# A change to a kernel

A Trainium2 kernel in raw Bass. Each change is traced through the code before it is run; then its result is given, and at the end why.

## The inputs

From the reference program:

~~~python
kernel_name = 'mk_decoder_postln_d4_seqx_r4_c4b520'
~~~

The reference program's inputs, by name, type and shape:

~~~text
x: float32 [8, 256, 256]
ctx_1024: float32 [8, 77, 256]
L0_attn_qkv_w: float32 [256, 768]
L0_attn_qkv_b: float32 [768]
L0_attn_w1_write: float32 [256, 64]
L0_attn_w2_write: float32 [256, 64]
L0_attn_w1_read: float32 [256, 64]
L0_attn_w2_read: float32 [256, 64]
L0_attn_kv_geo_w: float32 [256, 512]
L0_attn_out_w: float32 [256, 256]
L0_attn_out_b: float32 [256]
L0_attn_kv_gate: float32 []
L0_attn_mem_scale: float32 [16]
L0_attn_decay_logits: float32 [16]
L0_xattn_ln1_w: float32 [256]
L0_xattn_ln1_b: float32 [256]
L0_xattn_ln2_w: float32 [256]
L0_xattn_ln2_b: float32 [256]
L0_xattn_Wq: float32 [256, 1024]
L0_xattn_Wkv: float32 [256, 2048]
L0_xattn_Wo: float32 [1024, 256]
L0_ffn_router_w: float32 [256, 8]
L0_ffn_w1: float32 [8, 256, 256]
L0_ffn_w2: float32 [8, 256, 256]
L0_ffn_shared_gate_up: float32 [256, 512]
L0_ffn_shared_down: float32 [256, 256]
L0_ffn_shared_gate_w: float32 [256, 1]
L1_attn_Wq: float32 [256, 256]
L1_attn_bq: float32 [256]
L1_attn_Wk: float32 [256, 256]
L1_attn_bk: float32 [256]
L1_attn_Wv: float32 [256, 256]
L1_attn_bv: float32 [256]
L1_xattn_ln1_g: float32 [256]
L1_xattn_ln1_b: float32 [256]
L1_xattn_ln2_g: float32 [256]
L1_xattn_ln2_b: float32 [256]
L1_xattn_Wq: float32 [256, 1024]
L1_xattn_Wkv: float32 [256, 2048]
L1_xattn_Wo: float32 [1024, 256]
L1_ffn_expert_sel: float32 [16, 256]
L1_ffn_keys: float32 [16, 256, 64]
L1_ffn_values: float32 [16, 64, 256]
L1_ffn_route_scale: float32 [1]
L2_attn_Wq_w: float32 [256, 256]
L2_attn_Wq_b: float32 [256]
L2_attn_Wk_w: float32 [256, 256]
L2_attn_Wk_b: float32 [256]
L2_attn_Wv_w: float32 [256, 256]
L2_attn_Wv_b: float32 [256]
L2_attn_Wo_w: float32 [256, 256]
L2_attn_Wo_b: float32 [256]
L2_xattn_Wq: float32 [256, 256]
L2_xattn_bq: float32 [256]
L2_xattn_Wk: float32 [256, 256]
L2_xattn_bk: float32 [256]
L2_xattn_Wv: float32 [256, 256]
L2_xattn_bv: float32 [256]
L2_xattn_Wp: float32 [256, 256]
L2_xattn_bp: float32 [256]
L2_ffn_rhs: float32 [256, 256]
L3_attn_W_in: float32 [1024, 256]
L3_attn_b_in: float32 [1024]
L3_attn_W_gate: float32 [512, 256]
L3_attn_b_gate: float32 [512]
L3_attn_W_out: float32 [256, 512]
L3_attn_b_out: float32 [256]
L3_attn_A_log: float32 [512, 16]
L3_attn_B_mat: float32 [512, 16]
L3_attn_C_mat: float32 [512, 16]
L3_attn_D_vec: float32 [512]
L3_xattn_Wq: float32 [256, 256]
L3_xattn_bq: float32 [256]
L3_xattn_Wk: float32 [256, 256]
L3_xattn_bk: float32 [256]
L3_xattn_Wv: float32 [256, 256]
L3_xattn_bv: float32 [256]
L3_xattn_Wo: float32 [256, 256]
L3_xattn_bo: float32 [256]
L3_ffn_gate_w: float32 [256, 8]
L3_ffn_w1: float32 [8, 256, 1024]
L3_ffn_w2: float32 [8, 1024, 256]
~~~

## The kernel

This version passes the check below. Parts that the changes do not touch are left out, as marked.

~~~python
from collections import namedtuple
from contextlib import ExitStack
import numpy as np
import concourse.bass as bass
from concourse import mybir
F32 = mybir.dt.float32
BF16 = mybir.dt.bfloat16
I32 = mybir.dt.int32
U32 = mybir.dt.uint32
ALU = mybir.AluOpType
ACT = mybir.ActivationFunctionType
AX = mybir.AxisListType
P = 128
B = 8
T = 256
D = 256
C = D // P
TT = T // P
N = B * T
H = 16
# ... lines 21 to 23 left out
CTX = 77
EPS = 1e-5
MASKED = -1e30
BANK = 512
# ... lines 28 to 31 left out
XD = 64
XI = H * XD
# ... lines 34 to 47 left out
    at, out = 0, {}
# ... lines 49 to 78 left out
    at, n = table[name]
    v = image[:, at:at + n]
    return v.rearrange("p (c n) -> p c n", c=chunks) if chunks else v
def tail_dve(nc, S, dve, meanwhile=None):
# ... lines 83 to 86 left out
        last = nc.vector.bn_aggr(S.mv[:, tt, :], S.bst[:, tt, :])
# ... lines 88 to 95 left out
        last = nc.vector.tensor_scalar(S.yn[:, tt, :], S.ysb[:, tt, :], S.mv[:, tt, 0:1], S.rstd[:, tt:tt + 1],
                                       ALU.subtract, ALU.mult)
# ... lines 98 to 119 left out
def tail_act(nc, S, act, slot, b):
# ... lines 121 to 123 left out
    nc.scalar.activation(S.x_t[:, :, bass.ds(b * T, T)],
                         S.O[:, slot, :].rearrange("p (c t) -> p c t", c=C), ACT.Copy).then_inc(S.o_free[slot], 1)
def pool_residual(nc, S, pool, b, bias=None):
# ... lines 127 to 135 left out
def dve_output(nc, S, dve, slot, meanwhile=None):
# ... lines 137 to 161 left out
def settle(engine, mark, total):
    engine.wait_ge(mark, total)
    engine.sem_inc(mark, -total)
def context_keys(nc, S, k, t):
    wk = part(S.arena[k % 2], PACK[k], "wk", C)
    for at, n in ((0, BANK), (BANK, B * CTX - BANK)):
# ... lines 168 to 171 left out
def cross16(nc, S, k, scale, first):
    W, TB, M = S.arena[k % 2], PACK[k], S.marks
    used = sum(n for _, n in TB.values())
    NK = B * CTX
    with ExitStack() as ctx:
        def sb(name, shape, dt=F32):
            return ctx.enter_context(nc.sbuf_tensor(f"{name}_{k}", shape, dt))
        v2 = W[:, used:used + B * H * 32].rearrange("p (b h m) -> p b h m", b=B, h=H)
# ... lines 180 to 186 left out
        attn_t = sb("attn_t", [P, 2, C, T])
# ... lines 188 to 217 left out
        def _(pe):
# ... lines 219 to 228 left out
            def values(pair):
                if pair >= 2:
                    pe.wait_ge(M.v_sb, pair - 1)
# ... lines 232 to 236 left out
                last.then_inc(M.v_full, 1)
# ... lines 238 to 276 left out
            def product(b, t):
                pe.wait_ge(M.exp_done, 2 * b + t + 1)
                if t == 0:
                    if b == 0:
                        pe.wait_ge(M.v_sb, B // 2)
# ... lines 282 to 365 left out
        def _(act):
            bk_even, bk_odd = part(W, TB, "bk_even"), part(W, TB, "bk_odd")
            even, odd = part(S.const, CONST, "even"), part(S.const, CONST, "odd")
            def queries(b):
                act.wait_ge(M.q_full, b + 1)
                for t in range(C):
                    last = nc.scalar.activation(q_pad[:, b % 3, 2 * t, :], S_q[:, t * T:(t + 1) * T], ACT.Identity,
                                                bias=bq_s[:, t:t + 1], scale=scale)
                last.then_inc(M.q_sb, 1)
            def exps(b, t):
                act.wait_ge(M.st_full, 2 * b + t + 1)
                nc.scalar.activation(prob_t[0:CTX, t, :, :, :].rearrange("p j s q -> p (j s q)"),
                                     S.R[0:CTX, :, :].rearrange("p a n -> p (a n)"), ACT.Exp).then_inc(M.exp_done, 1)
            def maxima(b):
                act.wait_ge(M.neg_full, b + 1)
                nc.scalar.activation(neg_t[:], S_q[0:H, 0:T], ACT.Copy).then_inc(M.neg_sb, 1)
# ... lines 382 to 387 left out
            for t in range(C):
                act.wait_ge(M.k_full, t + 1)
                nc.scalar.activation(k_nat[:, t, :], S.R[:, t, 0:NK], ACT.Identity, bias=bk_odd[:, t:t + 1], scale=odd).then_inc(M.k_sb, 1)
# ... lines 391 to 413 left out
        def _(dve):
# ... lines 415 to 446 left out
            nc.vector.tensor_scalar(bq_s[:], part(W, TB, "bq"), scale, None, ALU.mult).then_inc(M.setup, 1)
# ... lines 448 to 452 left out
            def values(pair):
                dve.wait_ge(M.v_full, pair + 1)
                for s in range(2):
                    heads = S.O[0:CTX, pair % 2, :].rearrange("p (b g m) -> p b g m", b=2, m=32)[:, :, :, 16 * s:16 * s + 16]
                    bias = bv[0:CTX, :].rearrange("p (g m) -> p g m", m=32)[:, :, 16 * s:16 * s + 16]
                    for i in range(2):
                        last = nc.vector.tensor_tensor(v2[0:CTX, 2 * pair + i, s:H:2, 16 * s:16 * s + 16], heads[:, i, :, :], bias, ALU.add)
                last.then_inc(M.v_sb, 1)
# ... lines 461 to 506 left out
def causal16(nc, S, k, scale):
    W, TB, M = S.arena[k % 2], PACK[k], S.marks
    used = sum(n for _, n in TB.values())
    with ExitStack() as ctx:
# ... lines 511 to 515 left out
        v2 = sb("v2", [P, 2, TT, H, 32])
# ... lines 517 to 520 left out
        attn_t = sb("attn_t", [P, 2, C, T])
# ... lines 522 to 558 left out
        def _(pe):
# ... lines 560 to 577 left out
            def values(b):
# ... lines 579 to 584 left out
                last.then_inc(M.v_full, 1)
# ... lines 586 to 609 left out
            def maxima_transposed(b):
# ... lines 611 to 613 left out
                else:
                    pe.wait_ge(M.v_sb, b + 1)
# ... lines 616 to 638 left out
            def product(b, t, kt):
                if kt == 0:
                    pe.wait_ge(M.exp_done, 3 * b + t + 1)
                    if t == 0:
                        pe.wait_ge(M.v_sb, b + 1)
# ... lines 644 to 658 left out
            def output(b):
# ... lines 660 to 663 left out
                if b + 3 < B:
                    pe.wait_ge(M.v_sb, b + 4)
# ... lines 666 to 670 left out
            def transposed(b):
                pe.wait_ge(M.yn_ready, b + 1)
                if b + 4 < B:
                    pe.wait_ge(M.v_sb, b + 5)
# ... lines 675 to 751 left out
        def _(act):
            bk_even, bk_odd = part(W, TB, "bk_even"), part(W, TB, "bk_odd")
            even, odd = part(S.const, CONST, "even"), part(S.const, CONST, "odd")
            def keys(b):
# ... lines 756 to 760 left out
                for t in range(C):
                    last = nc.scalar.activation(k_pad[:, b % 3, 2 * t, :], S_q[:, t * T:(t + 1) * T], ACT.Identity,
                                                bias=bk_even[:, t:t + 1], scale=even)
                last.then_inc(M.k_sb, 1)
            def queries(b):
                act.wait_ge(M.q_full, b + 1)
                for t in range(C):
                    last = nc.scalar.activation(q_pad[:, b % 3, 2 * t, :], S_q[:, t * T:(t + 1) * T], ACT.Identity,
                                                bias=bq_s[:, t:t + 1], scale=scale)
# ... lines 770 to 773 left out
            def maxima(b):
                act.wait_ge(M.neg_full, b + 1)
                nc.scalar.activation(neg_t[:], S_y[0:H, 0:T], ACT.Copy).then_inc(M.neg_sb, 1)
# ... lines 777 to 807 left out
        def _(dve):
# ... lines 809 to 816 left out
            def values(b):
                dve.wait_ge(M.v_full, b + 1)
# ... lines 819 to 824 left out
                last.then_inc(M.v_sb, 1)
# ... lines 826 to 851 left out
            nc.vector.tensor_scalar(bq_s[:], part(W, TB, "bq"), scale, None, ALU.mult).then_inc(M.setup, 1)
# ... lines 853 to 899 left out
def block16(nc, S, k, scale):
    W, TB, M = S.arena[k % 2], PACK[k], S.marks
    used = sum(n for _, n in TB.values())
    with ExitStack() as ctx:
# ... lines 904 to 908 left out
        v2 = sb("v2", [P, 3, TT, H, 32])
# ... lines 910 to 913 left out
        attn_t = sb("attn_t", [P, 2, C, T])
# ... lines 915 to 942 left out
        def _(pe):
# ... lines 944 to 959 left out
            def values(b):
# ... lines 961 to 966 left out
                last.then_inc(M.v_full, 1)
# ... lines 968 to 998 left out
            def maxima_transposed(b):
# ... lines 1000 to 1004 left out
                else:
                    pe.wait_ge(M.v_sb, b + 1)
# ... lines 1007 to 1009 left out
            def product(b):
                pe.wait_ge(M.exp_done, b + 1)
                pe.wait_ge(M.v_sb, b + 1)
# ... lines 1013 to 1033 left out
            def output(b):
                pe.wait_ge(M.attn_ready, b + 1)
                if b + 3 < B:
                    pe.wait_ge(M.v_sb, b + 4)
# ... lines 1038 to 1098 left out
        def _(act):
            bk_even, bk_odd = part(W, TB, "bk_even"), part(W, TB, "bk_odd")
            even, odd = part(S.const, CONST, "even"), part(S.const, CONST, "odd")
            def keys(b):
# ... lines 1103 to 1107 left out
                for t in range(C):
                    last = nc.scalar.activation(k_pad[:, b % 3, 2 * t, :], S_q[:, t * T:(t + 1) * T], ACT.Identity,
                                                bias=bk_even[:, t:t + 1], scale=even)
                last.then_inc(M.k_sb, 1)
            def queries(b):
                act.wait_ge(M.q_full, b + 1)
                for t in range(C):
                    last = nc.scalar.activation(q_pad[:, b % 3, 2 * t, :], S_q[:, t * T:(t + 1) * T], ACT.Identity,
                                                bias=bq_s[:, t:t + 1], scale=scale)
# ... lines 1117 to 1121 left out
            def maxima(b):
                act.wait_ge(M.neg_full, b + 1)
                nc.scalar.activation(neg_t[:], S_y[0:H, 0:T], ACT.Copy).then_inc(M.neg_sb, 1)
# ... lines 1125 to 1149 left out
        def _(dve):
# ... lines 1151 to 1158 left out
            def values(b):
                dve.wait_ge(M.v_full, b + 1)
# ... lines 1161 to 1166 left out
                last.then_inc(M.v_sb, 1)
# ... lines 1168 to 1195 left out
            nc.vector.tensor_scalar(bq_s[:], part(W, TB, "bq"), scale, None, ALU.mult).then_inc(M.setup, 1)
# ... lines 1197 to 1230 left out
def geometry16(nc, S, k, scale):
    W, TB, M = S.arena[k % 2], PACK[k], S.marks
    spare = S.arena[(k + 1) % 2]
# ... lines 1234 to 1237 left out
        at = [(i, name) for i in range(-AHEAD, B + 4) for name, of in jobs.items() if 0 <= i + of < B]
# ... lines 1239 to 1242 left out
    with ExitStack() as ctx:
        def sb(name, shape, dt=F32):
            return ctx.enter_context(nc.sbuf_tensor(f"{name}_{k}", shape, dt))
        v2 = W[:, used:used + 4 * TT * H * 32].rearrange("p (b t h m) -> p b t h m", b=4, t=TT, h=H)
# ... lines 1247 to 1260 left out
        met = scratch(RT * T).rearrange("p (j t) -> p j t", j=RT)
# ... lines 1262 to 1272 left out
        attn_t = sb("attn_t", [P, 2, C, T])
# ... lines 1274 to 1312 left out
        def _(pe):
# ... lines 1314 to 1452 left out
            def product(b, t, kt):
                if kt == 0:
                    pe.wait_ge(M.exp_done, 3 * b + t + 1)
                    if t == 0:
                        pe.wait_ge(M.v_sb, b + 1)
# ... lines 1458 to 1553 left out
            settle(pe, M.v_sb, B)
# ... lines 1555 to 1565 left out
        def _(act):
# ... lines 1567 to 1574 left out
            def line_parts(i, w, tt):
                if (i, f"l{'wr'[w]}{tt}") in line_at:
                    line_full()
                    nc.scalar.activation(lines[:, tt, w, :], S_q[:, 0:384], ACT.Copy).then_inc(M.qb_done, 1)
            def geometric(i, tt):
                if tt == 0 and (i, "ng0") in mixed_at:
                    mixed_full()
                    nc.scalar.activation(geo[:, 0, :, :].rearrange("p a n -> p (a n)"), S_y, ACT.Copy).then_inc(M.yb_done, 1)
                if tt == 1 and (i, "ng1") in line_at:
                    line_full()
                    nc.scalar.activation(geo[:, 1, :, :].rearrange("p a n -> p (a n)"), S_q, ACT.Copy).then_inc(M.qb_done, 1)
            def memory(i):
                if (i, "mem") in mixed_at:
                    mixed_full()
                    nc.scalar.activation(gate.rearrange("p t h -> p (t h)"), S_y[:, 0:TT * H], ACT.Exp, scale=-1.0).then_inc(M.yb_done, 1)
            def keys(i):
                if (i, "kt") in mixed_at:
# ... lines 1592 to 1595 left out
                    for t in range(C):
                        nc.scalar.activation(k_nat[:, t, :], S_y[:, t * T:(t + 1) * T], ACT.Identity, bias=even, scale=odd)
                    for t in range(C):
                        last = nc.scalar.activation(k_pad[:, b % 3, 2 * t, :], S_y[:, t * T:(t + 1) * T], ACT.Identity, bias=odd, scale=even)
                    last.then_inc(M.yb_done, 1)
                    act.drain().then_inc(M.k_sb, 1)
            def queries(i):
                if (i, "q") in line_at:
                    line_full()
                    for t in range(C):
                        last = nc.scalar.activation(q_pad[:, (i + 1) % 3, 2 * t, :], S_q[:, t * T:(t + 1) * T], ACT.Identity,
                                                    bias=bq_s[:, t:t + 1], scale=scale)
# ... lines 1608 to 1612 left out
            def maxima(b):
                mixed_full()
                nc.scalar.activation(neg_t[:], S_y[0:H, 0:T], ACT.Copy).then_inc(M.yb_done, 1)
                act.drain().then_inc(M.neg_sb, 1)
            def transposed(b):
                mixed_full()
                y = S_y if b < B - 1 else S_q
                nc.scalar.activation(S.x_t[:, :, b * T:(b + 1) * T], y.rearrange("p (c t) -> p c t", c=C), ACT.Copy)\
                    .then_inc(M.yb_done, 1)
            act.wait_ge(S.weights_ready[k], 16)
            nc.scalar.activation(lam[:], part(W, TB, "decay"), ACT.Exp, scale=-1.0)
            nc.scalar.activation(lam_rows[:], part(W, TB, "decay_rows"), ACT.Exp, scale=-1.0).then_inc(M.lam_exp, 1)
# ... lines 1625 to 1650 left out
        def _(dve):
# ... lines 1652 to 1684 left out
            def gated(b):
# ... lines 1686 to 1697 left out
                for s in range(2):
                    for tt in range(TT):
                        last = nc.vector.tensor_tensor(
                            v2[:, b % 4, tt, s:H:2, 16 * s:16 * s + 16],
                            kv[:, tt, 1, :].rearrange("p (g m) -> p g m", m=32)[:, :, 16 * s:16 * s + 16],
                            geo[:, tt, 1, :].rearrange("p (g m) -> p g m", m=32)[:, :, 16 * s:16 * s + 16], ALU.add)
                last.then_inc(M.v_sb, 1)
# ... lines 1705 to 1712 left out
            def quotient(b):
# ... lines 1714 to 1716 left out
                nc.vector.tensor_tensor(attn_t[:, b % 2, :, :].rearrange("p c t -> p (c t)"), S_num, rec[:], ALU.mult)\
# ... lines 1718 to 1739 left out
            nc.vector.tensor_scalar(bq_s[:], part(W, TB, "bq"), scale, None, ALU.mult).then_inc(M.setup, 1)
            nc.vector.memset(ones2[:], 0.0)
            nc.vector.memset(v2, 0.0)
# ... lines 1743 to 1789 left out
        def _(pool):
# ... lines 1791 to 1810 left out
            for i in range(-AHEAD, B + 3):
# ... lines 1812 to 1816 left out
                    nc.gpsimd.tensor_tensor(rstd[:, b % 2, :], rstd[:, b % 2, :], part(S.const, CONST, "neg_half")[:, 0:TT], ALU.pow)\
                        .then_inc(M.rstd_ready, 1)
                if i + 2 < B:
                    features(i + 2)
                if 0 <= b and b + 2 < B:
# ... lines 1822 to 1843 stand in the diff
        if b < 0:
            return 0
        at = PERCEIVER_JOBS.index(name)
        return job_at[b, at // 3, at % 3] + 1
    with ExitStack() as ctx:
        def sb(name, shape, dt=F32):
            return ctx.enter_context(nc.sbuf_tensor(f"{name}_{k}", shape, dt))
        q_t = [spare[:, 0:HP * T].rearrange("p (h t) -> p h t", h=HP), sb("q_t", [P, HP, T])[:]]
        at = HP * T
        k_t = [spare[:, at:at + HP * XK].rearrange("p (h n) -> p h n", h=HP), sb("k_t", [P, HP, XK])[:]]
        at += HP * XK
        v = [spare[:, at:at + 3 * XI].rearrange("p (c n) -> p c n", c=3), sb("v", [P, 3, XI])[:]]
        at += 3 * XI
# ... lines 1857 to 1862 stand in the diff
        keys_in = sb("keys_in", [P, 2, C, XK])
        prob = sb("prob", [P, 2, 2, XK])
        prob_t = sb("prob_t", [P, 2, 2, 3, T])
        neg_max = sb("neg_max", [P, 2, 2])
        den = sb("den", [P, 2, 2])
        rec = sb("rec", [P, 2, 2])
        attn_t = sb("attn_t", [P, 2, HP, T])
        lst = sb("lst", [P, TT, 6])
# ... lines 1871 to 1882 stand in the diff
        def _(pe):
            wq, wkv, wo = part(W, TB, "wq", C), part(W, TB, "wkv", C), part(W, TB, "wo", XI // P)
            def job(name, b, bank):
                keys = keys_in[:, b % 2, :, :]
                i = int(name[1:]) if name[1:].isdigit() else 0
                if name == "lat":
                    pe.wait_ge(M.lat_ready, b + 1)
                    for tt in range(TT):
                        for c in range(C):
                            last = nc.tensor.transpose(bank[:, (c * TT + tt) * P:(c * TT + tt + 1) * P], lat[:, tt, c * P:(c + 1) * P], S.ident)
                elif name[0] == "q":
                    for h in range(2):
                        for c in range(C):
# ... lines 1896 to 1903 stand in the diff
                elif name[0] == "v":
                    kc, n, first = KC[i // 2]
# ... lines 1906 to 1911 stand in the diff
                    n = LC[i][1]
                    for c in range(C):
                        last = nc.tensor.transpose(bank[:, c * P:c * P + n], ctx_n[0:n, i, c * P:(c + 1) * P], S.ident[0:n, 0:n])
                elif name[0] == "o":
                    pe.wait_ge(M.attn_ready, HP * (b + 1))
                    for c in range(HP):
                        last = nc.tensor.matmul(bank[:, 0:D], attn_t[:, b % 2, c, i * P:(i + 1) * P], wo[:, c, :],
                                                start=(c == 0), stop=(c == HP - 1))
                else:
                    pe.wait_ge(M.yn_ready, b + 1)
                    for c in range(C):
# ... lines 1923 to 1929 stand in the diff
                    n = job_at[b, hp, slot]
                    if n >= 1:
                        pe.wait_ge(M.x_done, n)
                    job(name, of, S_x)
            def scores(g):
                b, u = g // U, g % U
                hp, qt = u // TT, u % TT
                if u == 0:
                    if b == 0:
                        pe.wait_ge(M.first_done, len(FIRST))
                    else:
                        pe.wait_ge(M.x_done, jobs_until(b - 1, "k7"))
# ... lines 1942 to 1954 left out
                        last = nc.tensor.transpose(S.T[0:n, i, kc * P:(kc + 1) * P], prob[:, g % 2, i, first:first + n], S.ident)
                last.then_inc(M.t_full, 1)
            def product(m):
                b, hp = m // HP, m % HP
                pe.wait_ge(M.pt_dve, 2 * m + 2)
# ... lines 1960 to 1969 stand in the diff
                                                prob_t[0:n, m % 2, i, kc, :], start=(kc == 0), stop=(kc == len(KC) - 1), skip_group_check=True)
# ... lines 1971 to 1979 stand in the diff
                job(name, 0, S.O[:, n % 2, :])
            for m in range(B * HP + 1):
                b, hp = m // HP, m % HP
                if m < B * HP:
# ... lines 1984 to 1988 left out
                if m < B * HP:
                    transposes(2 * m)
                beside(b, hp, 1)
                if m < B * HP:
                    transposes(2 * m + 1)
                beside(b, hp, 2)
            for hp in range(1, HP):
                for slot in range(3):
                    if list(jobs(B, hp))[slot] in (("o0", B - 1), ("tail", B - 1)):
# ... lines 1998 to 2000 left out
            settle(pe, M.first_done, len(FIRST))
            settle(pe, M.cnt_sb, 1)
            if contexts:
                settle(pe, M.cn_ready, 1)
            settle(pe, M.x_done, len(steady))
            settle(pe, M.lat_ready, B)
            settle(pe, M.pt_dve, B * U)
            settle(pe, M.pt_act, B * U)
            settle(pe, M.rec_ready, B * U)
# ... lines 2010 to 2015 stand in the diff
            done = [0]
            ctx_w, ctx_b, lat_w, lat_b = (part(W, TB, name) for name in ("ctx_w", "ctx_b", "lat_w", "lat_b"))
            def context(b):
                for c in range(C):
                    last = nc.scalar.activation(keys_in[:, b % 2, c, 0:CTX], S.ctx_hat[:, c, b * CTX:(b + 1) * CTX], ACT.Identity,
                                                bias=ctx_b[:, c:c + 1], scale=ctx_w[:, c:c + 1])
                return last
            def job(name, b, bank, mark):
                i = int(name[1:]) if name[1:].isdigit() else 0
                if name == "lat" and b >= 1:
                    context(b)
                done[0] += 1
                act.wait_ge(M.xa_full, done[0])
                if name == "lat":
                    for c in range(C):
                        last = nc.scalar.activation(keys_in[:, b % 2, c, CTX:XK], bank[:, c * T:(c + 1) * T], ACT.Identity,
                                                    bias=lat_b[:, c:c + 1], scale=lat_w[:, c:c + 1])
                elif name[0] == "q":
                    last = nc.scalar.activation(q_t[b % 2][:, 2 * i:2 * i + 2, :].rearrange("p h t -> p (h t)"), bank, ACT.Copy, scale=XD ** -0.5)
# ... lines 2035 to 2040 stand in the diff
                                                bank[:, 0:2 * P].rearrange("p (c t) -> p c t", c=C)[:, :, 0:n], ACT.Copy)
                else:
                    last = nc.scalar.activation(S.x_t[:, :, b * T:(b + 1) * T], bank.rearrange("p (c t) -> p c t", c=C), ACT.Copy)
                last.then_inc(mark, 1)
            def beside(b, hp, slot):
                if (b, hp, slot) in job_at:
                    name, of = list(jobs(b, hp))[slot]
                    if name[0] in ACT_JOBS:
                        job(name, of, S_x, M.x_done)
            def exps(g):
                act.wait_ge(M.max_done, g + 1)
                for i in range(2):
                    last = nc.scalar.activation(prob[:, g % 2, i, :], S.R[:, g % 2, i * BANK:i * BANK + XK], ACT.Exp,
                                                bias=neg_max[:, g % 2, i:i + 1], accum_out=den[:, g % 2, i:i + 1])
                last.then_inc(M.exp_done, 1)
            def evacuate(g):
                m, qt = g // TT, g % TT
                act.wait_ge(M.t_full, g + 1)
                nc.scalar.activation(prob_t[:, m % 2, 1, :, qt * P:(qt + 1) * P],
# ... lines 2060 to 2069 stand in the diff
                if m < B * HP:
                    exps(2 * m)
                    exps(2 * m + 1)
                beside(b, hp, 0)
                if m < B * HP:
                    evacuate(2 * m)
                beside(b, hp, 1)
                if m < B * HP:
                    evacuate(2 * m + 1)
                beside(b, hp, 2)
            for hp in range(1, HP):
                for slot in range(3):
                    beside(B, hp, slot)
            settle(act, M.xa_full, done[0])
            settle(act, M.max_done, B * U)
        @block.vector
        def _(dve):
            done = [0]
            def job(name, b, bank, mark):
                i = int(name[1:]) if name[1:].isdigit() else 0
                done[0] += 1
                dve.wait_ge(M.xd_full, done[0])
                if name[0] == "k":
                    nc.vector.tensor_copy(k_t[b % 2][:, i, :], bank[:, 0:XK]).then_inc(mark, 1)
                else:
                    nc.vector.tensor_tensor(S.ysb[:, i, :], bank[:, 0:D], S.x_nat[:, b * TT + i, :], ALU.add).then_inc(mark, 1)
                    dve.drain()
                    nc.vector.bn_stats(S.bst[:, i, :], S.ysb[:, i, :])
                    if i == TT - 1:
                        dve.drain()
                        for tt in range(TT):
                            last = nc.vector.bn_aggr(S.mv[:, tt, :], S.bst[:, tt, :])
                        last.then_inc(M.ln_stat, 1)
            def beside(b, hp, slot):
                if (b, hp, slot) in job_at:
                    name, of = list(jobs(b, hp))[slot]
                    if name[0] not in ACT_JOBS:
                        job(name, of, S_x, M.x_done)
# ... lines 2108 to 2122 left out
            def attended(m):
                b, hp = m // HP, m % HP
                dve.wait_ge(M.o_full, m + 1)
                nc.vector.tensor_copy(attn_t[:, b % 2, hp, :], S_o[:, 0:T]).then_inc(M.attn_ready, 1)
                if m == HP * (B - 1) - 1:
# ... lines 2128 to 2135 left out
            def latents(b):
                dve.wait_ge(M.lat_rstd, b + 1)
                for tt in range(TT):
                    last = nc.vector.tensor_scalar(lat[:, tt, :], S.x_nat[:, b * TT + tt, :], lmv[:, tt, 0:1], lrs[:, tt:tt + 1],
# ... lines 2140 to 2151 left out
            if contexts:
                nc.vector.memset(cmv[:], 1.0)
                dve.wait_ge(M.c_in, 16 * len(LC))
                for t, n in LC:
                    nc.vector.bn_stats(cst[0:n, t, :], ctx_n[0:n, t, :])
                dve.drain()
                for t, n in LC:
                    last = nc.vector.bn_aggr(cmv[0:n, t, :], cst[0:n, t, :])
                last.then_inc(M.c_stat, 1)
            latent_statistics(1)
            if contexts:
                dve.wait_ge(M.c_rstd, 1)
                for t, n in LC:
                    last = nc.vector.tensor_scalar(ctx_n[0:n, t, :], ctx_n[0:n, t, :], cmv[0:n, t, 0:1], crs[0:n, t:t + 1],
                                                   ALU.subtract, ALU.mult)
                last.then_inc(M.cn_ready, 1)
            for n, name in enumerate(FIRST):
                if name[0] == "k":
                    job(name, 0, S.O[:, n % 2, :], M.first_done)
            dve.wait_ge(M.first_done, 1)
            latents(1)
            for m in range(B * HP + 1):
                b, hp = m // HP, m % HP
                if m < B * HP:
                    maxima(2 * m)
                    maxima(2 * m + 1)
                if m >= 1:
                    attended(m - 1)
                if m < B * HP:
# ... lines 2181 to 2183 left out
                if m < B * HP:
                    evacuate(2 * m)
                beside(b, hp, 1)
                if m < B * HP:
# ... lines 2188 to 2199 left out
            if contexts:
                settle(dve, M.c_in, 16 * len(LC))
                settle(dve, M.c_rstd, 1)
            settle(dve, M.xd_full, done[0])
            settle(dve, M.s_full, B * U)
            settle(dve, M.o_full, B * HP)
# ... lines 2206 to 2208 left out
        def _(pool):
# ... lines 2210 to 2221 left out
            if contexts:
# ... lines 2223 to 2225 left out
                nc.gpsimd.tensor_tensor(crs[:], crs[:], neg_half[:, 0:len(LC)], ALU.pow).then_inc(M.c_rstd, 1)
            latent_rstd(1)
            for m in range(B * HP):
                b, hp = m // HP, m % HP
# ... lines 2230 to 2234 left out
            if contexts:
# ... lines 2236 to 2250 left out
        last = nc.tensor.transpose(S.O[:, 0, i * P:(i + 1) * P], logits_t[:, i * P:(i + 1) * P], S.ident)
    last.then_inc(S.q_full, 1)
def act_logits(nc, S, act, logits_t):
    act.wait_ge(S.logits_full, 1)
    act.sem_inc(S.logits_full, -1)
    nc.scalar.activation(logits_t[:], S.T[:, 0, :], ACT.Copy).then_inc(S.logits_sb, 1)
# ... lines 2257 to 2260 left out
def dve_top(nc, S, dve, gate, prob, top, index, index_f, pick, n, experts):
# ... lines 2262 to 2265 left out
    for tt in range(NT):
        nc.vector.max_index(index[:, tt, :], top[:, tt, :], prob[:, tt, :])
    dve.drain()
    nc.vector.tensor_copy(index_f[:], index[:])
# ... lines 2270 to 2286 left out
def moe_silu(nc, S, k):
    W, TB = S.arena[k % 2], PACK[k]
# ... lines 2289 to 2296 left out
    w1_at, w2_at = TB["w1"][0], TB["w2"][0]
    plane = W[:, 0:J * D].rearrange("p (j t d) -> p j t d", j=K2, t=NT)
    with ExitStack() as ctx:
# ... lines 2300 to 2305 left out
        index = sb("index", [P, NT, 8], U32)
# ... lines 2307 to 2350 left out
        def _(sp):
# ... lines 2352 to 2360 left out
            for mark, n in ((G.x_rows, 16), (G.picked, 1), (G.counted, 1), (G.placed, 4), (G.tabled, 1), (G.rows_known, 1),
                            (G.experts_known, 1), (G.xt_full, NS), (G.xt_sb, NS), (G.hid_full, NS), (G.hid_sb, NS), (G.ht_full, NS),
                            (G.ht_sb, NS), (G.out_full, NS), (G.ye_sb, NS)):
                sp.sem_inc(mark, -n)
            settle(sp, G.past_all, 4)
            for mark, n in ((G.sh_gate_full, B), (G.sh_up_full, B), (G.sh_gate_sb, B), (G.sh_up_sb, B), (G.sh_prod, B), (G.sh_out_full, B),
                            (G.sh_scaled, EARLY), (G.sh_added, B), (G.weighed, 4), (G.joined, 4), (G.stat, 4), (G.rstd_ready, 4),
                            (G.normed, 4), (G.xt_new, B), (G.xt_done, B)):
                sp.sem_inc(mark, -n)
# ... lines 2370 to 2372 left out
        def _(pe):
# ... lines 2374 to 2390 left out
            def sh_out(b):
# ... lines 2392 to 2394 left out
                elif b > EARLY:
# ... lines 2396 to 2433 left out
            def rows_in(t):
# ... lines 2435 to 2437 left out
                elif t == 1:
# ... lines 2439 to 2505 left out
        def _(act):
# ... lines 2507 to 2517 left out
            def sh_up(b):
                act.wait_ge(G.sh_up_full, b + 1)
                nc.scalar.activation(up[:], S.R[:, 1, 0:FC * T], ACT.Copy).then_inc(G.sh_up_sb, 1)
            def sh_out(b):
# ... lines 2522 to 2525 left out
                for tt in range(TT):
                    last = nc.scalar.activation(scaled[:, tt, :], S.T[:, 1, tt * D:(tt + 1) * D], ACT.Copy,
                                                scale=shared_gate[:, b * TT + tt:b * TT + tt + 1])
# ... lines 2529 to 2794 left out
def moe_relu(nc, S, k):
    W, TB, M = S.arena[k % 2], PACK[k], S.marks
# ... lines 2797 to 2799 left out
    with ExitStack() as ctx:
# ... lines 2801 to 2804 left out
        index = sb("index", [P, NT, 8], U32)
# ... lines 2806 to 2901 left out
        def _(act):
# ... lines 2903 to 2905 left out
            nc.scalar.activation(prob[:], prob[:], ACT.Exp, scale=-1.0).then_inc(S.p_ready, 1)
            for j, bank in enumerate(banks):
                act.wait_ge(M.k_full, j + 1)
                nc.scalar.activation(gate_t[:, j * BANK:(j + 1) * BANK], bank[0:64, :], ACT.Copy).then_inc(M.k_sb, 1)
            settle(act, M.k_full, len(banks))
            def spread(b, half):
# ... lines 2912 to 2914 left out
                nc.scalar.activation(gates[:, half, :, :], S.T[:], ACT.Copy).then_inc(M.kg_ready, 1)
# ... lines 2916 to 3020 left out
def int8_product(nc, S, k):
    W, TB, M = S.arena[k % 2], PACK[k], S.marks
    with ExitStack() as ctx:
# ... lines 3024 to 3096 left out
        def _(act):
            def rows(b):
# ... lines 3099 to 3101 left out
                nc.scalar.activation(rows_q[:, b % 2, :, :].rearrange("p c t -> p (c t)"), S.T[:, b % 2, :], ACT.Identity,
                                     bias=unround[:, 0:1]).then_inc(M.rows_ready, 1)
# ... lines 3104 to 3109 left out
            nc.scalar.activation(rhs_q[:].rearrange("p c n -> p (c n)"), S.O[:, 0, :], ACT.Copy).then_inc(M.k_sb, 1)
# ... lines 3111 to 3203 left out
def selective_scan(nc, S, k):
    W, TB, M = S.arena[k % 2], PACK[k], S.marks
    spare = S.arena[(k + 1) % 2]
    used = sum(n for _, n in TB.values())
    CT, NS, DEEP, HELD, PAIR = 4, 16, 6, 10, 2
    UNITS = B // PAIR * CT
    STEPS = UNITS * NS
    with ExitStack() as ctx:
# ... lines 3212 to 3231 left out
        def of(name, ct):
# ... lines 3233 to 3244 left out
        def _(pe):
# ... lines 3246 to 3259 left out
            def inputs(i):
                if i >= 1:
                    pe.wait_ge(M.x_done, i)
                project(i, "wx", S_x, M.qd_full)
            def skipped(i):
                if i >= 2:
                    pe.wait_ge(M.prod_done, i - 1)
                pe.wait_ge(M.x_done, i + 1)
# ... lines 3268 to 3351 left out
        def _(act):
            def deltas(i):
                act.wait_ge(M.qa_full, 2 * i + 1)
                nc.scalar.activation(delta[:, i % 2, :], S_d, ACT.Relu, bias=of("bd", i % CT)).then_inc(M.d_done, 1)
            def inputs(i):
                act.wait_ge(M.qd_full, i + 1)
                nc.scalar.activation(xp[:, i % 2, :], S_x, ACT.Identity, bias=of("bx", i % CT)).then_inc(M.x_done, 1)
            def gates(i):
                act.wait_ge(M.qa_full, 2 * i + 2)
                nc.scalar.activation(gated[:, i % 3, :], S_d, ACT.Tanh, bias=half_bg[:, i % CT, :], scale=0.5).then_inc(M.g_done, 1)
            def decays(i, n):
# ... lines 3363 to 3365 left out
                nc.scalar.activation(decay[:, q % DEEP, :].rearrange("p (b t) -> p b t", b=PAIR)[:, :, 1:T],
                                     delta[:, i % 2, :].rearrange("p (b t) -> p b t", b=PAIR)[:, :, 1:T], ACT.Exp,
                                     scale=neg_a[:, i % CT, n:n + 1]).then_inc(M.exp_done, 1)
# ... lines 3369 to 3372 left out
            def odd_part(i):
                act.wait_ge(M.odd_full, i + 1)
                nc.scalar.activation(odd[:], sums(i, 1), ACT.Copy).then_inc(M.odd_sb, 1)
# ... lines 3376 to 3418 left out
        def _(dve):
            def weighted(i):
                dve.wait_ge(M.d_done, i + 1)
                dve.wait_ge(M.x_done, i + 1)
# ... lines 3423 to 3500 left out
def moe_capacity(nc, S, k, out):
    W, TB, M = S.arena[k % 2], PACK[k], S.marks
    FC = F3 // P
# ... lines 3504 to 3506 left out
    spare = S.arena[(k + 1) % 2]
# ... lines 3508 to 3510 left out
    with ExitStack() as ctx:
# ... lines 3512 to 3543 left out
        w1 = sb("w1", [P, 2, C, F3])
        w2 = sb("w2", [P, 2, FC, D])
# ... lines 3546 to 3551 left out
        def _(sp):
            def weights(e, s):
                sp.dma_start(w1[:, s, :, :], S.w1_dram[e * P:(e + 1) * P, :].rearrange("p (c f) -> p c f", c=C)).then_inc(S.ew_ready[s], 16)
                sp.dma_start(w2[:, s, :, :], S.w2_dram[e * P:(e + 1) * P, :].rearrange("p (c f) -> p c f", c=FC)).then_inc(S.ew_ready[s], 16)
# ... lines 3556 to 3574 left out
        def _(pe):
# ... lines 3576 to 3588 left out
            nc.tensor.matmul(S.O[:, 1, 0:NT * E3], tri, flat, start=True, stop=True).then_inc(S.v_full, 1)
# ... lines 3590 to 3598 left out
            last.then_inc(S.v_full, 1)
# ... lines 3600 to 3606 left out
            last.then_inc(S.v_full, 1)
# ... lines 3608 to 3690 left out
        def _(act):
# ... lines 3692 to 3695 left out
            def transposes():
                for c in range(C):
                    act.wait_ge(S.at_full, 1)
                    act.sem_inc(S.at_full, -1)
                    nc.scalar.activation(xe_t[:, c, :], S.T[:, c, 0:CAP], ACT.Copy).then_inc(S.t_free[c], 1)
            transposes()
            for e in range(E3):
# ... lines 3703 to 3710 left out
                if e == 0:
                    settle(act, M.rstd_ready, 1)
                    for tt in range(HALF, NT):
                        last = nc.scalar.activation(y[:, tt, :], S.x_nat[:, tt, :], ACT.Identity, bias=shift[:, tt:tt + 1], scale=rstd[:, tt:tt + 1])
# ... lines 3715 to 3719 left out
                for h in range(2):
                    third = S.O[:, 1, 0:P] if e < E3 - 1 else S.T[:, 0, 0:P]
                    last = nc.scalar.activation(ye[0:HB, s, 2, h * P:(h + 1) * P], third[h * HB:(h + 1) * HB, :], ACT.Copy)
# ... lines 3723 to 3725 left out
        def _(dve):
# ... lines 3727 to 3754 left out
            dve.wait_ge(S.v_full, 1)
            dve.sem_inc(S.v_full, -1)
# ... lines 3757 to 3792 left out
            dve.wait_ge(S.v_full, 1)
            dve.sem_inc(S.v_full, -1)
# ... lines 3795 to 3801 left out
            dve.wait_ge(S.v_full, 1)
            dve.sem_inc(S.v_full, -1)
# ... lines 3804 to 3926 left out
def decoder(nc, dram, layers=range(12)):
    with ExitStack() as ctx:
        S = Shared()
# ... lines 3930 to 3935 left out
        S.max_ready = sem("max_ready")
        S.p_ready = sem("p_ready")
        S.o_full = sem("o_full")
        S.q_full = sem("q_full")
        S.logits_full = sem("logits_full")
        S.logits_sb = sem("logits_sb")
        S.v_full = sem("v_full")
        S.v_full_act = sem("v_full_act")
        S.h_full = sem("h_full")
        S.h_full_up = sem("h_full_up")
        S.y_full = sem("y_full")
        S.at_full = sem("at_full")
        S.yt_full = sem("yt_full")
        S.ln_stat = sem("ln_stat")
        S.ln_rstd = sem("ln_rstd")
        S.yn_ready_pe = sem("yn_ready_pe")
        S.yn_ready_pool = sem("yn_ready_pool")
        S.yn_free = sem("yn_free")
        S.x_ready = sem("x_ready")
        S.xres_ready = sem("xres_ready")
        S.xres_free = sem("xres_free")
        S.xc_ready = sem("xc_ready")
        S.xc_free = sem("xc_free")
        S.setup_act = sem("setup_act")
        S.setup_dve = sem("setup_dve")
        S.hid_free = sem("hid_free")
        S.h_ready = sem("h_ready")
        S.sg_ready = sem("sg_ready")
        S.sh_ready = sem("sh_ready")
        S.to_ready = sem("to_ready")
        S.scattered = sem("scattered")
        S.ye_free = sem("ye_free")
        S.ye_ready = sem("ye_ready")
        S.out_stored = sem("out_stored")
        S.r_free = sems("r_free")
        S.t_free = sems("t_free")
        S.o_free = sems("o_free")
        S.ew_ready = sems("ew_ready")
        S.ew_free = sems("ew_free")
        S.fetched = sems("fetched", 4)
        S.sent = sems("sent")
        S.rows_fetched = sems("rows_fetched", 8)
        S.rows_sent = sems("rows_sent", 6)
        S.xe_free = sems("xe_free")
        S.weights_ready = sems("weights_ready", len(PACK))
        S.marks = Marks(*[sem(f"a_{name}") for name in Marks._fields])
        loaded = ctx.enter_context(nc.semaphore("loaded"))
        set_up = ctx.enter_context(nc.semaphore("set_up"))
        S.x_nat = sb("x_nat", [P, B * TT, D])
        S.x_pad = sb("x_t", [P, C, N + 1])
        S.x_t = S.x_pad[:, :, 0:N]
        S.ctx_t = sb("ctx_t", [P, C, B * CTX])
        S.ctx_hat = sb("ctx_hat", [P, C, B * CTX])
        S.const = sb("const", [P, sum(n for _, n in CONST.values())])
        S.masks = sb("masks", [P, 3, P], BF16)
        ident_b = sb("ident_b", [P, P], BF16)
        S.arena = [sb(f"arena{i}", [P, W_COLS]) for i in range(2)]
        S.xc = sb("xc", [P, C, 1 + T])
        S.xres = sb("xres", [P, TT, D])
        S.ysb = sb("ysb", [P, TT, D])
        S.yn = sb("yn", [P, TT, D])
        S.bst = sb("bst", [P, TT, 6])
        S.mv = sb("mv", [P, TT, 2])
        S.rstd = sb("rstd", [P, TT])
        S.ident = part(S.const, CONST, "ident")
        S.ident_b = ident_b[:]
        S.R = ctx.enter_context(nc.psum_tensor("R", [P, 2, 2 * BANK], F32))
        S.T = ctx.enter_context(nc.psum_tensor("T", [P, 2, BANK], F32))
        S.O = ctx.enter_context(nc.psum_tensor("O", [P, 2, BANK], F32))
# ... lines 4005 to 4010 stand in the diff
            def _(sp):
                sp.dma_start(S.x_t[:], dram["x_t"].rearrange("(c p) n -> p c n", p=P)).then_inc(loaded, 16)
                sp.dma_start(S.const[:], dram["const"]).then_inc(loaded, 16)
                prefetch(nc, S, sp, layers[0])
# ... lines 4015 to 4056 left out
def pack_inputs(i):
# ... lines 4058 to 4071 left out
    def mha(wq, bq, wk, bk, wv, bv, wo=None, bo=None):
        none = np.zeros((D, D), f)
        return [mat(wq), mat(wk), mat(wv), mat(none if wo is None else wo), cols(bq), cols(bk), rep(bv),
                rep(np.zeros(D, f) if bo is None else bo),
                np.where(even, cols(bk), 1.0), np.where(even, 1.0, cols(bk))]
    def xatt(p, w1, b1, w2, b2):
        return [mat(i[p + "Wq"]), mat(i[p + "Wkv"]), mat(i[p + "Wo"]), cols(i[w1]), cols(i[b1]), cols(i[w2]), cols(i[b2])]
# ... lines 4079 to 4099 left out
    row, to = np.arange(P)[:, None], np.arange(8 * P)[None, :]
# ... lines 4101 to 4120 left out
    x, c = np.asarray(i["x"]).reshape(N, D), np.asarray(i["ctx_1024"]).reshape(B * CTX, D)
# ... lines 4122 to 4131 left out
    arrays |= {"x": x, "x_t": x.T, "ctx": c, "ctx_t": c.T, "const": const,
               "w1": np.concatenate([mat(e) for e in np.asarray(i["L3_ffn_w1"])], 0),
               "w2": np.concatenate([mat(e) for e in np.asarray(i["L3_ffn_w2"])], 0)}
    return {n: np.ascontiguousarray(v, dtype=f) for n, v in arrays.items()}
def kernel(**inputs):
# ... lines 4137 to 4140 left out
    dram = {n: nc.dram_tensor(f"{n}_dram", a.shape, F32, kind="ExternalInput").ap() for n, a in arrays.items()}
    dram["out"] = nc.dram_tensor("out_dram", (N, D), F32, kind="ExternalOutput").ap()
# ... lines 4143 to 4145 left out
~~~

## The check

Each version is built for the chip and then run in the instruction-level simulator with its race detector on. The run must end, and the outputs must be finite and agree with the reference within bounds. A version can fail by a data race, a semaphore race, a deadlock, NaN or inf, wrong values, a read of memory that it has not written, or a refusal by the build. The simulator fills memory that was never written with NaN and refuses most reads of bytes that still belong to an earlier tile.

## Change 1, to the kernel above

~~~diff
--- before.py
+++ after.py
@@ -1822,22 +1822,24 @@
                     residual(b + 2)
             settle(pool, M.line_ready, B)
             settle(pool, M.ln_stat, B)
-PERCEIVER_JOBS = ("v3", "v5", "lat", "o0", "q0", None, "o1", "q1", None, "q2", "k0", "k1", "q3", "k2", "tail",
-                  "v0", "k3", "k4", "v1", "k5", "k6", "v2", "k7", "v4")
+PERCEIVER_JOBS = ("v3", "lat", None, "o0", "q0", None, "o1", "q1", None, "q2", "k0", "k1", "q3", "k2", "tail",
+                  "v0", "k3", "k4", "v1", "k5", "k6", "v2", "k7", None)
 def perceiver(nc, S, k, contexts):
     W, TB, M = S.arena[k % 2], PACK[k], S.marks
     spare = S.arena[(k + 1) % 2]
     HP = H // 2
     U = TT * HP
     KC = [(0, P, CTX), (1, P, CTX + P), (2, CTX, 0)]
+    NC = B * CTX
     LC = [(t, min(P, B * CTX - t * P)) for t in range(-(-B * CTX // P))]
     ACT_JOBS = ("l", "q", "v", "t")
     def jobs(b, hp):
         for name in PERCEIVER_JOBS[3 * hp:3 * hp + 3]:
-            of = None if name is None else b - 1 if name[0] in "ot" else b if name in ("v3", "v5") else b + 1
+            of = None if name is None else b - 1 if name[0] in "ot" else b if name == "v3" else b + 1
             yield (name, of) if of is not None and 0 <= of < B else None
     FIRST = ("lat", "q0", "q1", "q2", "q3") + (("c0", "c1", "c2", "c3", "c4") if contexts else ()) + (
-        "k0", "k1", "k2", "k3", "k4", "k5", "k6", "k7", "v0", "v1", "v2", "v4")
+        "w0", "w1", "w2", "w3", "w4", "w5", "w6", "w7", "w8", "w9",
+        "k0", "k1", "k2", "k3", "k4", "k5", "k6", "k7", "v0", "v1", "v2")
     steady = [(b, hp, i) for b in range(B + 1) for hp in range(HP) for i, job in enumerate(jobs(b, hp)) if job]
     job_at = {slot: n for n, slot in enumerate(steady)}
     def jobs_until(b, name):
@@ -1857,6 +1859,7 @@
         lat = spare[:, at:at + TT * D].rearrange("p (t d) -> p t d", t=TT)
         at += TT * D
         ctx_n = spare[:, at:at + len(LC) * D].rearrange("p (t d) -> p t d", d=D)
+        ctx_s = spare[:, at:at + C * NC].rearrange("p (c n) -> p c n", c=C)
         cst = sb("cst", [P, len(LC), 6])
         cmv = sb("cmv", [P, len(LC), 2])
         crs = sb("crs", [P, len(LC)])
@@ -1871,12 +1874,26 @@
         lmv = sb("lmv", [P, TT, 2])
         lrs = sb("lrs", [P, TT])
         S_o, S_x = S.O[:, 0, :], S.O[:, 1, :]
+        early_attn = attn_t[:].rearrange("p a h t -> p (a h t)")
+        ctx_v = [v[1][:, t, :] for t in range(3)] + [early_attn[:, t * XI:(t + 1) * XI] for t in range(2)]
         block = ctx.enter_context(nc.Block())
+        def ctx_v_done(t):
+            return FIRST.index(f"w{2 * t + 1}") + 1
         @block.sync
         def _(sp):
             if contexts:
                 for t, n in LC:
                     sp.dma_start(ctx_n[0:n, t, :], S.ctx_dram[t * P:t * P + n, :]).then_inc(M.c_in, 16)
+            for t, n in LC:
+                sp.wait_ge(M.first_done, ctx_v_done(t))
+                sp.dma_start(S.v_dram[t * P:t * P + n, :], ctx_v[t][0:n, :]).then_inc(M.v_full, 16)
+            settle(sp, M.v_full, 16 * len(LC))
+            for b in range(B):
+                if b >= 1:
+                    sp.wait_ge(M.v_sb, 16 * b)
+                if b >= 2:
+                    sp.wait_ge(M.o_full, HP * (b - 1))
+                sp.dma_start(v[b % 2][0:CTX, 2, :], S.v_dram[b * CTX:(b + 1) * CTX, :]).then_inc(M.v_sb, 16)
             settle(sp, M.spare_free, 1)
             prefetch(nc, S, sp, k + 1)
         @block.tensor
@@ -1896,8 +1913,6 @@
                             last = nc.tensor.matmul(bank[:, h * T:(h + 1) * T], wq[:, c, (2 * i + h) * P:(2 * i + h + 1) * P],
                                                     keys[:, c, CTX:XK], start=(c == 0), stop=(c == C - 1))
                 elif name[0] == "k":
-                    if b == 0:
-                        pe.wait_ge(M.cnt_sb, 1)
                     for c in range(C):
                         last = nc.tensor.matmul(bank[:, 0:XK], wkv[:, c, i * P:(i + 1) * P], keys[:, c, :],
                                                 start=(c == 0), stop=(c == C - 1))
@@ -1906,6 +1921,13 @@
                     for c in range(C):
                         last = nc.tensor.matmul(bank[0:n, :], keys[:, c, first:first + n],
                                                 wkv[:, c, XI + i % 2 * BANK:XI + (i % 2 + 1) * BANK],
+                                                start=(c == 0), stop=(c == C - 1))
+                elif name[0] == "w":
+                    t, n = LC[i // 2]
+                    if i == 0:
+                        pe.wait_ge(M.cnt_sb, 1)
+                    for c in range(C):
+                        last = nc.tensor.matmul(bank[0:n, :], ctx_s[:, c, t * P:t * P + n], wkv[:, c, XI + i % 2 * BANK:XI + (i % 2 + 1) * BANK],
                                                 start=(c == 0), stop=(c == C - 1))
                 elif name[0] == "c":
                     pe.wait_ge(M.cn_ready, 1)
@@ -1923,7 +1945,7 @@
                         for tt in range(TT):
                             last = nc.tensor.transpose(bank[:, (c * TT + tt) * P:(c * TT + tt + 1) * P],
                                                        S.x_nat[:, b * TT + tt, c * P:(c + 1) * P], S.ident)
-                last.then_inc(M.xa_full if name[0] in ACT_JOBS + ("c",) else M.xd_full, 1)
+                last.then_inc(M.xd_full if name[0] in "ko" else M.xa_full, 1)
             def beside(b, hp, slot):
                 if (b, hp, slot) in job_at:
                     name, of = list(jobs(b, hp))[slot]
@@ -1960,10 +1982,12 @@
                 pe.wait_ge(M.pt_act, 2 * m + 2)
                 if m >= 1:
                     pe.wait_ge(M.attn_ready, m)
-                if hp == 0 and b >= 1:
-                    pe.wait_ge(M.x_done, jobs_until(b - 1, "v4"))
+                if hp == 0:
+                    pe.wait_ge(M.v_sb, 16 * (b + 1))
+                    if b >= 1:
+                        pe.wait_ge(M.x_done, jobs_until(b - 1, "v2"))
                 if hp == HP // 2:
-                    pe.wait_ge(M.x_done, jobs_until(b, "v5"))
+                    pe.wait_ge(M.x_done, jobs_until(b, "v3"))
                 for kc, n, first in KC:
                     for i in range(2):
                         last = nc.tensor.matmul(S_o[XD * i:XD * (i + 1), 0:T], v[b % 2][0:n, kc, (2 * hp + i) * XD:(2 * hp + i + 1) * XD],
@@ -1971,9 +1995,9 @@
                 last.then_inc(M.o_full, 1)
             pe.wait_ge(S.weights_ready[k], 16)
             for n, name in enumerate(FIRST):
-                if name in ("lat", "k0"):
+                if name in ("lat", "w0"):
                     keep_warm(nc, S, S.R[:, 0, 0:BANK], 4 if name == "lat" else 2)
-                if name in ("q0", "k0", "k1", "v0", "v1"):
+                if name in ("q0", "w0", "k0", "k1", "v0", "v1"):
                     pe.wait_ge(M.first_done, n)
                 elif n >= 2:
                     pe.wait_ge(M.first_done, n - 1)
@@ -2010,6 +2034,7 @@
             settle(pe, M.attn_ready, B * HP)
             pe.sem_inc(M.t_full, -B * U)
             settle(pe, M.exp_done, B * U)
+            settle(pe, M.v_sb, 16 * B)
             settle(pe, M.yn_ready, B)
         @block.scalar
         def _(act):
@@ -2035,6 +2060,9 @@
                 elif name[0] == "v":
                     kc, n, first = KC[i // 2]
                     last = nc.scalar.activation(v[b % 2][0:n, kc, i % 2 * BANK:(i % 2 + 1) * BANK], bank[0:n, :], ACT.Copy)
+                elif name[0] == "w":
+                    t, n = LC[i // 2]
+                    last = nc.scalar.activation(ctx_v[t][0:n, i % 2 * BANK:(i % 2 + 1) * BANK], bank[0:n, :], ACT.Copy)
                 elif name[0] == "c":
                     t, n = LC[i]
                     last = nc.scalar.activation(S.ctx_hat[:, :, t * P:t * P + n],
@@ -2060,10 +2088,14 @@
                                      S.T[:, 1, 0:3 * P].rearrange("p (c q) -> p c q", c=3), ACT.Copy).then_inc(M.pt_act, 1)
             act.wait_ge(S.weights_ready[k], 16)
             for n, name in enumerate(FIRST):
-                if name == "k0":
+                if name == "w0":
                     act.drain()
+                    if contexts:
+                        act.wait_ge(M.first_done, n)
+                    for c in range(C):
+                        nc.scalar.activation(ctx_s[:, c, :], S.ctx_hat[:, c, :], ACT.Identity, bias=ctx_b[:, c:c + 1], scale=ctx_w[:, c:c + 1])
                     context(0).then_inc(M.cnt_sb, 1)
-                if name[0] in ACT_JOBS + ("c",):
+                if name[0] not in "ko":
                     job(name, 0, S.O[:, n % 2, :], M.first_done)
             for m in range(B * HP + 1):
                 b, hp = m // HP, m % HP
@@ -4005,6 +4037,7 @@
         S.packs = [dram[f"pack{i}"] for i in range(len(PACK))]
         S.ctx_dram, S.w1_dram, S.w2_dram = dram["ctx"], dram["w1"], dram["w2"]
         S.xe_dram = nc.dram_tensor("slots_in", (E3 * CAP + N, D), F32, kind="Internal").ap()
+        S.v_dram = nc.dram_tensor("context_values", (B * CTX, XI), F32, kind="Internal").ap()
         S.planes = nc.dram_tensor("planes", (2 * N, D), F32, kind="Internal").ap()
         with nc.Block() as block:
             @block.sync
~~~

### Trace

1. Hunks in order.
 - Job table: `v4` and `v5` leave, `lat` moves to index 1, `None` fills indices 2 and 23. `NC = 616`. `FIRST` drops `v4` and gains `w0`–`w9`.
 - `ctx_s`, a view of `spare` at the same offset as `ctx_n`.
 - `early_attn` and `ctx_v` alias `v[1]` and `attn_t`. SP stores to `S.v_dram` (`M.v_full`) and loads `v[b % 2][0:CTX, 2, :]` (`M.v_sb`).
 - PE: the `cnt_sb` wait moves from `k` to `w0`, there is a new `w` job, and `then_inc` selects by `"ko"`.
 - `product` waits on `v_sb`, `v2` and `v3`. `keep_warm` and the first_done list gain `w0`. `settle(pe, M.v_sb, 16 * B)` is added.
 - ACT: a `w` evacuation; `ctx_s` and `context(0)` are formed at `w0`.
 - `context_values`, a (616, 1024) Internal DRAM tensor.

2. Shapes. `LC` is four tiles of 128 and one of 104. `ctx_s` takes 2·616 = 1232 columns at an offset where `ctx_n` already takes 5·256 = 1280, so it fits in the arena wherever `ctx_n` did. `attn_t` holds 2·8·256 = 4096 columns and `early_attn` uses 0–2047, its first half. `v[1][:, t, :]` is 1024 wide, which matches a row of `v_dram`. No new SBUF tensor is allocated.

3. Does `ctx_s` overwrite `ctx_n` too early? With contexts, `FIRST` is lat, q0–q3, c0–c4, w0 and so on, with w0 at n = 10. ACT runs `act.wait_ge(M.first_done, n)` after its own ten jobs, and each of those waited on `xa_full` from the PE transposes that read `ctx_n`. All reads of `ctx_n` precede the write. The same wait covers the ACT read of `S.ctx_hat` after the c jobs wrote it. Without contexts, nothing in the block uses `ctx_n`, and `ctx_hat` has no writer here.

4. Who writes the operands of w0? `pe.wait_ge(M.cnt_sb, 1)` at `i == 0` stands before the first `w` matmul. ACT increments it on the last `context(0)` activation, after both `ctx_s` activations in the same strict FIFO queue. Removing the wait from `k0` loses nothing: k0 comes later on PE, behind w0. The value is ctx_hat·w + b, the same formula `context` uses, and the columns `XI + i % 2 * BANK` are those of the old v4 and v5.

5. Banks during `FIRST`, without contexts: w0 is n = 5 and waits first_done 5. w1 (n = 6) waits 5, and its bank 0 was last used by n = 4, which is done at count 5. w9 is n = 14. k0 is n = 15 and waits 15, so every ACT job has finished before DVE jobs begin. k1 waits 16. k2 waits 16, when its bank's last user k0 is done. v0 (n = 23) waits 23. Could DVE increments satisfy a threshold early? SP waits for 7, 9, 11, 13 and 15 (plus 5 with contexts), all reached by ACT alone, since no k starts before the last of them.

6. Routing of completions. `w`, `c`, `l`, `q`, `v` and `t` go to `xa_full`; `k` and `o` go to `xd_full`. ACT takes `name[0] not in "ko"` in `FIRST`, while DVE takes only `k`. The counts match on both sides, and `settle(act, M.xa_full, done[0])` counts w jobs through `done`.

7. Store then load. Five stores share `v_full`, but the only wait is `settle(sp, M.v_full, 16 * len(LC))` = 80, the full total, so no partial count is trusted. The loads are issued afterwards, as the Trainium skill's DMA page requires of a DMA that reads what an earlier one wrote. Rows 0–615 and both 512-column halves are written, so no NaN is loaded.

8. Load loop by hand. b = 0 has no wait and goes into `v[0]`. b = 1 waits v_sb 16 and overwrites `v[1][0:77, 2]`, which was `ctx_v[2]`; its store landed at v_full 80. b = 2 waits 32 and o_full 8, so products 0–7 (batch 0) have read `v[0]`. b = 7 waits 112 and o_full 48, so batches 0–5 are done. Each load waits for all earlier ones, so the shared semaphore never mixes two loads in flight. PE waits 16·(b+1) before `hp == 0` of batch b. No cycle: load b needs only batch b−2.

9. Do later writers hit `ctx_v` while stores still read it? `attended(0)` writes `attn_t` after o_full 1, hence after product(0), hence after v_sb 16, hence after v_full 80. ACT's v0 for batch 1 overwrites `v[1][:, 0, :]` at slot (0, 5, 0). The placement of `product` is in left-out lines, but `attended(m - 1)` and the `B * HP + 1` loop show it trailing by at most one m, so product(0) precedes hp 5 on PE. ACT waits on `xa_full` for that job. Ordered.

10. Steady jobs. `jobs_until(b - 1, "v2")` is slot (b−1, 7, 0), which covers v0, v1 and v2. For b ≤ 7 its target batch b exists. v3 (chunk 1, heads 8–15) is at (b, 0, 0) and is awaited at hp 4, whose heads are 8 and 9. `"v3"` maps to batch b, the rest unchanged. The old `v5` wait guarded context values, now guarded by v_sb.

11. `lat` one slot earlier: `context(b+1)` writes `keys_in[(b+1) % 2]`, last read by v3 of batch b−1 in loop b−1. ACT itself evacuated that job after its `xa_full`. The v3 of batch b reads the other parity. PE and ACT both call `beside(…, 1)` after the first transposes or evacuation, so their orders agree. The issue points of `latents` for later batches are in left-out lines; nothing printed conflicts.

12. Counter resets. PE subtracts first_done and v_sb only after product(56) saw v_sb = 128, which requires all SP waits on these two to have passed. DVE subtracts o_full after 64, past SP's last wait of 48, by the same chain. `v_sb` and `v_full` have no other user in the printed perceiver lines. Their zero on entry rests on earlier layers; geometry shows `settle(pe, M.v_sb, B)`.

13. `spare_free`: the hint `m == HP * (B - 1) - 1` is m = 55, the end of batch 6, the last user of `v[0]`. SP's load for b = 6 landed before those products, so the prefetch follows it.

14. Every suspicion closed. The riskiest access is the reuse of `v[1]` and `attn_t` as staging, closed by `settle(sp, M.v_full, 16 * len(LC))` ahead of the load that product(0) awaits. The remaining doubt is left-out lines that might name `v4` or `v5`. The forecast is that the version passes.

Verdict before the run: it passes the check (chance of passing: 86 in 100).

### Result

The version passed the check. It also gave the right result on a Trainium2 chip.

## Why change 1 passed

A near version failed with a semaphore race:

~~~text
SemaphoreRace: DVE (I-7055) increments semaphore 210:a_first_done from 13 to 14 and is not ordered after PE (I-3294)'s wait for it >= 13, which can be met by Activation (I-6194) (incremented it to 13) and also by this update: on hardware the wait may pass after either.
~~~

From that version to this one (the hunks that bear on the fault; one other is left out):

~~~diff
--- before.py
+++ after.py
@@ -1834,5 +1834,4 @@
     LC = [(t, min(P, B * CTX - t * P)) for t in range(-(-B * CTX // P))]
     ACT_JOBS = ("l", "q", "v", "t")
-    DVE_W = ("w1", "w3", "w5", "w7", "w9")
     def jobs(b, hp):
         for name in PERCEIVER_JOBS[3 * hp:3 * hp + 3]:
@@ -1947,5 +1946,5 @@
                             last = nc.tensor.transpose(bank[:, (c * TT + tt) * P:(c * TT + tt + 1) * P],
                                                        S.x_nat[:, b * TT + tt, c * P:(c + 1) * P], S.ident)
-                last.then_inc(M.xd_full if name in DVE_W or name[0] in "ko" else M.xa_full, 1)
+                last.then_inc(M.xd_full if name[0] in "ko" else M.xa_full, 1)
             def beside(b, hp, slot):
                 if (b, hp, slot) in job_at:
@@ -1999,5 +1998,5 @@
                 if name in ("lat", "w0"):
                     keep_warm(nc, S, S.R[:, 0, 0:BANK], 4 if name == "lat" else 2)
-                if name in ("q0", "w0", "w1", "w2", "k0", "k1", "v0", "v1"):
+                if name in ("q0", "w0", "k0", "k1", "v0", "v1"):
                     pe.wait_ge(M.first_done, n)
                 elif n >= 2:
@@ -2097,5 +2096,5 @@
                         nc.scalar.activation(ctx_s[:, c, :], S.ctx_hat[:, c, :], ACT.Identity, bias=ctx_b[:, c:c + 1], scale=ctx_w[:, c:c + 1])
                     context(0).then_inc(M.cnt_sb, 1)
-                if name[0] not in "ko" and name not in DVE_W:
+                if name[0] not in "ko":
                     job(name, 0, S.O[:, n % 2, :], M.first_done)
             for m in range(B * HP + 1):
@@ -2123,8 +2122,5 @@
                 done[0] += 1
                 dve.wait_ge(M.xd_full, done[0])
-                if name[0] == "w":
-                    t, n = LC[i // 2]
-                    nc.vector.tensor_copy(ctx_v[t][0:n, i % 2 * BANK:(i % 2 + 1) * BANK], bank[0:n, :]).then_inc(mark, 1)
-                elif name[0] == "k":
+                if name[0] == "k":
                     nc.vector.tensor_copy(k_t[b % 2][:, i, :], bank[:, 0:XK]).then_inc(mark, 1)
                 else:
@@ -2203,5 +2199,5 @@
                 last.then_inc(M.cn_ready, 1)
             for n, name in enumerate(FIRST):
-                if name[0] == "k" or name in DVE_W:
+                if name[0] == "k":
                     job(name, 0, S.O[:, n % 2, :], M.first_done)
             dve.wait_ge(M.first_done, 1)
~~~

The easiest place to break was the counter `M.first_done`, which ACT and DVE both raise. In `FIRST`, PE usually runs two jobs ahead and waits `n - 1`, so two bank evacuations are in flight. That count names one job only if their increments are ordered, as they are when both belong to one engine.

Here `if name[0] not in "ko":` gives every w job to ACT. PE waits the full `n` before `w0`, `k0`, `k1`, `v0` and `v1`, so ACT and DVE are never in flight together.

The near version gave odd w jobs to DVE through `DVE_W`. It made only `w0`, `w1` and `w2` wait `n`. With the five c jobs, `w4` is n = 14 and waits 13 while `w2` (ACT) and `w3` (DVE) are both open. The message shows this: PE's wait >= 13 can be met by Activation's increment or by DVE's 13 to 14. The message names no jobs, so w2, w3 and w4 are likely. Passing on DVE's update would let w4 write bank 0 before `w2` was copied out; that harm was not run.

The rule behind the message: another engine's increment that could also meet a wait must be ordered after it or after the increments that it counted. The `v_full` hunk does not bear on it.

The trace in hindsight. Step 5 decided it: it asked "Could DVE increments satisfy a threshold early?" and closed it with ACT alone doing the w jobs and k0 waiting 15 without contexts (20 with). It spelled this out for SP; for PE it gave bank waits and the full waits at k0, k1 and v0, and left `v1` unnamed. Step 3 overstates one reason: of ACT's ten jobs only the five c jobs waited on transposes that read `ctx_n`, which is enough for its conclusion. Steps 9, 11 and 14 leaned on left-out lines: where `product` is issued, when `latents` runs for later batches, and whether `v4` or `v5` is still named. Step 12 took zero counters on entry partly from earlier layers. The simulator pass settles these doubts for this version under the check; the correct chip result is separate evidence.

To carry over. When jobs sharing one completion counter are split between engines, check each wait that leaves two jobs in flight: if different engines finish them and nothing orders their increments, the count does not say which is done. Keep such a run on one engine, wait for the full count at each change of engine, or order the increments in another way.
